# A change to a kernel

A Trainium2 kernel in raw Bass. Each change is traced through the code before it is run; then its result is given, and at the end why.

## The inputs

From the reference program:

~~~python
kernel_name = 'mk_xattn_ffn_d2_seqx_r4_218cd8'
~~~

The reference program's inputs, by name, type and shape:

~~~text
x: float32 [4, 1024, 256]
ctx_1024: float32 [4, 77, 256]
mask_SxS2_bk1: bool [1024, 77]
L0_xattn_W_q: float32 [256, 256]
L0_xattn_b_q: float32 [256]
L0_xattn_W_k: float32 [256, 256]
L0_xattn_b_k: float32 [256]
L0_xattn_W_v: float32 [256, 256]
L0_xattn_b_v: float32 [256]
L0_xattn_W_o: float32 [256, 256]
L0_xattn_b_o: float32 [256]
L0_ffn_Wg: float32 [256, 32]
L0_ffn_W1: float32 [32, 256, 128]
L0_ffn_W2: float32 [32, 128, 256]
L0_ffn_W3: float32 [32, 256, 128]
L0_ffn_Ws1: float32 [256, 256]
L0_ffn_Ws2: float32 [256, 256]
L0_ffn_Ws3: float32 [256, 256]
L1_xattn_Wq: float32 [256, 256]
L1_xattn_bq: float32 [256]
L1_xattn_Wk: float32 [256, 256]
L1_xattn_bk: float32 [256]
L1_xattn_Wv: float32 [256, 256]
L1_xattn_bv: float32 [256]
L1_xattn_We: float32 [256, 256]
L1_xattn_be: float32 [256]
L1_ffn_k0: bool [512, 1024]
L1_ffn_k1: bool [1024, 1024]
L1_ffn_k2: bool [1024, 256]
L1_ffn_s0: float32 []
L1_ffn_s1: float32 []
L1_ffn_s2: float32 []
~~~

## The kernel

This version passes the check below. Parts that the changes do not touch are left out, as marked.

~~~python
import math
from contextlib import ExitStack
import concourse.bass as bass
from concourse import mybir
F32, F32R = mybir.dt.float32, mybir.dt.float32r
BF16, F16 = mybir.dt.bfloat16, mybir.dt.float16
I32, U32, U8 = mybir.dt.int32, mybir.dt.uint32, mybir.dt.uint8
ALU = mybir.AluOpType
ACT = mybir.ActivationFunctionType
X_AXIS = mybir.AxisListType.X
ds = bass.ds
P = 128
BATCH, SEQ, D = 4, 1024, 256
KC = D // P
TOKENS = BATCH * SEQ
TILES = TOKENS // P
MT = 4
MACROS = TILES // MT
MW = MT * P
BT = SEQ // P
HEADS, HD = 16, 16
KEYS, KPAD, KEYW = 77, 80, 78
GROUPS = 4
GROUP = P // GROUPS
# ... lines 25 to 27 left out
VW = HD + 1
# ... lines 29 to 32 left out
EXPERTS, TOPK, HID = 32, 4, 128
CAP = 4 * TOKENS * TOPK // EXPERTS
ETILES = TOKENS * TOPK // P + EXPERTS
AHEAD = 8
REGION = CAP + P
SLOTS = EXPERTS * REGION
ROW = D + 3 * TOPK
# ... lines 40 to 47 stand in the diff
TOP_AT = 4
CONVERT_AT = tuple(range(24, 72, 3)) + tuple(range(100, 124, 3))
SUBTRACT_AT = (92, 94, 96, 98)
# ... lines 51 to 77 left out
    def done(self, ins):
        self.n += 1
        ins.then_inc(self.sem, 1)
        self.eng.wait_ge(self.sem, self.base + self.n)
def build(nc, a, out):
# ... lines 83 to 104 left out
    X = always("X", [P, TILES, D])
    ident = always("ident", [P, P])
    ident_b = always("ident_b", [P, P], BF16)
    ones = always("ones", [P, P])
    ones_b = always("ones_b", [P, P], BF16)
    before = always("before", [P, P], BF16)
# ... lines 111 to 120 left out
    QT = always("QT", [P, KC, TOKENS])
# ... lines 122 to 127 left out
    scale = always("scale", [P, 1])
# ... lines 129 to 131 left out
    class Norm:
        def __init__(self, st, sem=sem):
# ... lines 134 to 148 left out
        def power(self, pool, m, u):
            pool.wait_ge(self.var_ready, m + 1)
            pool.sem_inc(self.held, 1)
            pool.tensor_scalar(self.var[u][:], self.mv[u][:, :, 1], EPS, None, ALU.add).then_inc(self.var_eps, 1)
            pool.wait_ge(self.var_eps, m + 1)
            pool.tensor_tensor(self.rstd[u][:], self.var[u][:], minus_half[:], ALU.pow).then_inc(self.rstd_ready, 1)
# ... lines 155 to 185 left out
    class KeysValues:
        def __init__(self, st, carve, w, psK, psE):
# ... lines 188 to 201 left out
            self.k_in, self.v_in, self.bv_in, self.rows_in, self.k_ready, self.k_done, self.k_out, self.v_done, self.v_out = (
                sem(s) for s in ("k_in", "v_in", "bv_in", "bk_in", "k_ready", "k_done", "k_out", "v_done", "v_out"))
# ... lines 204 to 240 left out
        def values(self, pe):
            pe.wait_ge(self.v_in, 16)
            for b in range(BATCH):
                if b % 2 == 0:
                    pe.wait_ge(self.k_out, b // 2 + 1)
                dst = self.psK[b // 2][0:KEYS, b % 2 * D:(b % 2 + 1) * D]
                for c in range(KC):
                    last = pe.matmul(dst, ctxT[:, c, b * KEYS:(b + 1) * KEYS], self.wv[:, c, :], start=c == 0, stop=c == KC - 1)
                if b % 2:
                    last.then_inc(self.v_done, 1)
        def values_out(self, dve):
            dve.wait_ge(self.vs_blank, 1)
            dve.wait_ge(self.bv_in, 16)
            for h in range(2):
                dve.wait_ge(self.v_done, h + 1)
                dve.tensor_tensor(self.VS[:, 2 * h:2 * h + 2, :, 0:HD],
                                  self.psK[h][0:KEYS, :].rearrange("p (b h v) -> p b h v", b=2, v=HD),
                                  self.bv.rearrange("p (h v) -> p h v", v=HD).unsqueeze(1).to_broadcast(
                                      [KEYS, 2, HEADS, HD]), ALU.add).then_inc(self.v_out, 1)
# ... lines 260 to 277 left out
        def top(self, dve):
# ... lines 279 to 287 left out
        def power(self, dve):
            own = self.own
            dve.wait_ge(self.v_turned, 1)
            own.done(dve.tensor_reduce(self.v_max[:], self.psE[0:1, 0:KEYS], X_AXIS, ALU.max))
            own.done(dve.tensor_scalar(self.v_exp[:], self.v_max[:].bitcast(I32), 23, None, ALU.arith_shift_right))
            own.done(dve.tensor_scalar(self.v_exp[:], self.v_exp[:], 14, None, ALU.max))
            dve.tensor_scalar(self.v_bits[:, 0:1], self.v_exp[:], -1, 267, ALU.mult, ALU.add)
            own.done(dve.tensor_scalar(self.v_bits[:, 1:2], self.v_exp[:], -13, None, ALU.add))
            dve.tensor_scalar(self.v_pair[:].bitcast(I32), self.v_bits[:], 23, None,
                              ALU.logical_shift_left).then_inc(self.v_paired, 1)
        def spread(self, pe):
            pe.wait_ge(self.v_paired, 1)
            pe.matmul(self.psE[:, 0:2], ones[0:1, :], self.v_pair[:], start=True, stop=True).then_inc(self.v_spread, 1)
        def scale(self, dve):
# ... lines 302 to 319 left out
    class Queries:
# ... lines 321 to 336 left out
        def power(self, pool, m):
            if m >= 2:
                pool.wait_ge(self.xn_ready, m - 1)
            pool.wait_ge(self.norm.var_ready, m + 1)
            pool.tensor_scalar(self.shift[m % 2][:], self.norm.mv[m % 2][:, :, 0], -1.0, None, ALU.mult)
            self.norm.power(pool, m, m % 2)
            pool.wait_ge(self.norm.rstd_ready, m + 1)
            pool.tensor_tensor(self.shift[m % 2][:], self.shift[m % 2][:], self.norm.rstd[m % 2][:],
                               ALU.mult).then_inc(self.shift_ready, 1)
# ... lines 346 to 389 left out
    def front(w):
        st = ExitStack()
# ... lines 392 to 398 left out
        kv = KeysValues(st, lambda n, s: space(st, n, s)[:], w, [psK[:, 0], psK[:, 1]], psK[:, 0])
# ... lines 400 to 403 left out
        with nc.Block() as block:
# ... lines 405 to 492 left out
            def _(act):
                for c in range(KC):
                    act.wait_ge(ctx_turned, c + 1)
                    act.activation(ctxT[:, c, :].rearrange("p (b k) -> p b k", k=KEYS),
                                   q.psQ[:, c].rearrange("p (b k) -> p b k", b=BATCH)[:, :, 0:KEYS],
                                   ACT.Copy).then_inc(ctx_out, 1)
# ... lines 499 to 535 left out
        st = ExitStack()
# ... lines 537 to 597 left out
    def attend(w, masked, clear_outputs, load_ahead, tail=None, gate=None):
        st = ExitStack()
# ... lines 600 to 602 left out
        mx = [space(st, "mx", [P, HEADS], F32R) for _ in range(2)]
# ... lines 604 to 609 left out
        psT = [banks(st, "psT", [P, 512]) for _ in range(2)]
        psO = banks(st, "psO", [P, 512])
        psM = banks(st, "psM", [P, 512])
        loaded, padded, scored, max_ready, shifted, expd, turned, hi_out, lo_out = (sem(s) for s in (
            "loaded", "padded", "scored", "max_ready", "shifted", "expd", "turned", "hi_out", "lo_out"))
        pv_done, rden_ready, normed, c_turned, c_out, y_done, added, biased, y_cleared, wo_scaled = (sem(s) for s in (
            "pv_done", "rden_ready", "normed", "c_turned", "c_out", "y_done", "added", "biased", "y_cleared", "wo_scaled"))
        CHUNKS = ((0, 4), (4, 8), (8, PCH))
        NG = len(CHUNKS)
        GW = HG * KEYW
        def ok(t):
            return not isinstance(t, int) or 0 <= t < TILES
        TURNS = []
# ... lines 623 to 629 stand in the diff
                body(t, t % 2)
                beside(t)
        def half(h):
            return psS[:, 2 * h:2 * h + 2, 0:GW].rearrange("p r (j k) -> p r j k", k=KEYW)[:, :, :, 0:KEYS]
        def piece(t, g):
            lo, hi = CHUNKS[g]
# ... lines 636 to 653 stand in the diff
            def _(sp):
                if tail:
# ... lines 656 to 659 left out
                sp.dma_start(bo[:], w["bo"].rearrange("(o n) -> o n", o=1).to_broadcast([P, D])).then_inc(loaded, 16)
                if load_ahead:
                    load_ahead(sp)
                if clear_outputs:
                    y_flat = y_rows.rearrange("(p n) d -> p (n d)", p=P)
                    width, n = zero_row[:].shape[1], 16
                    for i in range(0, TOKENS * TOPK * D // P, n * width):
                        sp.dma_start(y_flat[:, i:i + n * width].rearrange("p (n w) -> p n w", w=width),
                                     zero_row[:].unsqueeze(1).to_broadcast([P, n, width])).then_inc(y_cleared, 16)
                    sp.wait_ge(y_cleared, 16 * (TOKENS * TOPK * D // P // (n * width)))
            @block.gpsimd
# ... lines 671 to 676 stand in the diff
                                       ALU.add).then_inc(biased, 1)
                if tail:
# ... lines 679 to 690 stand in the diff
                    dve.wait_ge(scored, 2 * t + h + 1)
                    if h == 0 and not below(t, 2):
                        dve.wait_ge(shifted, 2 * t - 2)
                    m = mx[u][:, h * HH:(h + 1) * HH].rearrange("p (r j) -> p r j", r=2)
                    dve.tensor_reduce(m, half(h), X_AXIS, ALU.max).then_inc(max_ready, 1)
                def low(t, u, g):
                    lo, hi = CHUNKS[g]
                    dve.wait_ge(hi_out, NG * t + g + 1)
                    if g == 0 and not below(t, 2):
                        dve.wait_ge(pv_done, t - 1)
                    dve.tensor_tensor(PLT[u][:, lo:hi], piece(t, g), PHT[u][:, lo:hi], ALU.subtract).then_inc(lo_out, 1)
                def norm(t, u):
                    dve.wait_ge(pv_done, t + 1)
                    o = psO[:, 0:HEADS * VW].rearrange("p (h v) -> p h v", v=VW)
                    dve.reciprocal(rden[:], o[:, :, HD]).then_inc(rden_ready, 1)
# ... lines 706 to 708 left out
                    dve.tensor_tensor(CX[u][:], o[:, :, 0:HD], rden[:].unsqueeze(2).to_broadcast([P, HEADS, HD]),
                                      ALU.mult).then_inc(normed, 1)
                def residual(t):
                    dve.wait_ge(y_done, t + 1)
                    dve.wait_ge(biased, t + 1)
                    dve.tensor_tensor(X[:, t:t + 1, :], X[:, t:t + 1, :], psM[:, D:2 * D].unsqueeze(1),
# ... lines 715 to 721 stand in the diff
                    if ok(t - 3):
                        dve.wait_ge(added, t - 2)
# ... lines 724 to 739 stand in the diff
                        norm(t - 2, u)
                    if gate:
# ... lines 742 to 757 left out
                dve.tensor_scalar(wo[:], wo[:], v_scale[:, 1:2], None, ALU.mult).then_inc(wo_scaled, 1)
# ... lines 759 to 762 left out
            def _(act):
                def exps(t, u, h):
                    act.wait_ge(shifted, 2 * t + h + 1)
                    if h == 0 and not below(t, 2):
                        act.wait_ge(turned, NG * (t - 1))
                    act.activation(PR[u][:, h * HH:(h + 1) * HH, 0:KEYS].rearrange("p (r j) k -> p r j k", r=2), half(h),
                                   ACT.Exp, scale=SCALE).then_inc(expd, 1)
                def high(t, u, g):
                    lo, hi = CHUNKS[g]
                    act.wait_ge(turned, NG * t + g + 1)
                    if g == 0 and not below(t, 2):
                        act.wait_ge(pv_done, t - 1)
                    act.activation(PHT[u][:, lo:hi], piece(t, g), ACT.Copy).then_inc(hi_out, 1)
                def context_out(t):
# ... lines 777 to 779 left out
                    act.activation(CT[:], psM[:, 0:D].rearrange("p (c q) -> p c q", q=P), ACT.Copy).then_inc(c_out, 1)
                def body(t, u):
# ... lines 782 to 790 left out
                        context_out(t - 2)
                    if gate:
# ... lines 793 to 801 stand in the diff
                act.wait_ge(padded, 2)
                for h in range(2):
                    exps(0, 0, h)
                steady(body, lambda t: tail and tail.scalar(act, t - TILES))
            @block.tensor
            def _(pe):
                def scores(t, u):
# ... lines 809 to 816 left out
                    for c in range(KC):
                        for r in range(GROUPS):
                            rows = slice(r * GROUP, (r + 1) * GROUP)
# ... lines 820 to 824 left out
                def shift(t, u, h):
                    pe.wait_ge(max_ready, 2 * t + h + 1)
                    for r in (2 * h, 2 * h + 1):
                        last = pe.matmul(psS[:, r, 0:GW].rearrange("p (j k) -> p j k", k=KEYW), minus_ident[:],
                                         mx[u][:, r * HG:(r + 1) * HG].unsqueeze(2).to_broadcast([P, HG, KEYW]),
                                         start=False, stop=True, skip_group_check=True)
                    last.then_inc(shifted, 1)
                def turn_probs(t, u, g):
# ... lines 833 to 835 left out
                    lo, hi = CHUNKS[g]
# ... lines 837 to 839 left out
                def values(t, u):
                    b = t // BT
                    if not below(t, 1):
                        pe.wait_ge(normed, t)
                    pe.wait_ge(lo_out, NG * t + NG)
                    for c in range(PCH):
                        for part, vs in ((PHT[u], (V1, V2)), (PLT[u], (V1,))):
                            for v in vs:
                                last = pe.matmul(
                                    psO[:, HEAD0[c] * VW:(HEAD0[c] + 3) * VW], part[:, c], v[:, b, c, :],
                                    start=c == 0 and part is PHT[u] and v is V1,
                                    stop=c == PCH - 1 and part is PLT[u], skip_group_check=True)
                    last.then_inc(pv_done, 1)
                def turn_context(t, u):
                    pe.wait_ge(normed, t + 1)
# ... lines 855 to 867 left out
                def body(t, u):
# ... lines 869 to 875 left out
                    if tail and from_end(t, TILES, 1):
                        tail.tensor(pe, t - TILES)
                    if ok(t + 1):
                        shift(t + 1, 1 - u, 0)
                        shift(t + 1, 1 - u, 1)
                    if ok(t):
                        turn_probs(t, u, 2)
# ... lines 883 to 894 stand in the diff
                        values(t - 1, 1 - u)
# ... lines 896 to 905 stand in the diff
                for t in range(TILES + 3):
                    body(t, t % 2)
        st.close()
    class Gate:
        def __init__(self, st):
            def keep(n):
                return nc.alloc_semaphore(f"gate_{n}")
            in_b1, in_b2 = carver(b1_flat), carver(b2_flat)
            self.rows = [in_b1("rows", [P, MT, ROW]) for _ in range(ROWBUFS - 1)]
            self.rows.append(space(st, "rows", [P, MT, ROW])[:])
            self.prod = in_b1("prod", [P, MT, TOPK, EXPERTS])
# ... lines 917 to 923 stand in the diff
            self.slotf = in_b2("slotf", [P, MT, TOPK])
            self.hot = in_b2("hot", [P, MT, TOPK, EXPERTS // 2]).bitcast(BF16)
            self.two = in_b2("two", [P, MT, 2, EXPERTS // 2]).bitcast(BF16)
            self.chosen = in_b2("chosen", [P, MT, EXPERTS // 2]).bitcast(BF16)
# ... lines 928 to 942 left out
        def due(self, t, k, n):
            m, rest = divmod(t - k, MT)
            return [m] if rest == 0 and 0 <= m < n else []
        def load(self, sp):
            sp.dma_start(self.wg, a["wg"].rearrange("(c p) n -> p c n", p=P)).then_inc(self.wg_in, 16)
            sp.dma_start(self.w1, a["ws1"].rearrange("(c p) n -> p c n", p=P)).then_inc(self.w1_in, 16)
        def recycled(self, eng, m):
            if m >= ROWBUFS:
                eng.wait_ge(self.scattered[m % ROWBUFS], SCATTERS * (m // ROWBUFS))
        def edges(self, pool):
            pool.tensor_scalar(self.name[:], expert_id[:], 1.0, None, ALU.add)
            pool.tensor_scalar(self.base[:], expert_id[:], float(REGION), None, ALU.mult).then_inc(self.based, 1)
            pool.wait_ge(self.based, 1)
            pool.tensor_scalar(self.edge[:], self.base[:], float(CAP), None, ALU.add).then_inc(self.edges_s, 1)
        def power(self, pool, m):
            u = m % 2
            if m >= 2:
                pool.wait_ge(self.xn_ready, 2 * (m - 1))
            pool.wait_ge(self.var_ready, m + 1)
            pool.tensor_scalar(self.off[u][:], self.mv[u][:, :, 0], -1.0, None, ALU.mult)
            pool.tensor_scalar(self.var[u][:], self.mv[u][:, :, 1], EPS, None, ALU.add).then_inc(self.var_eps, 1)
            pool.wait_ge(self.var_eps, m + 1)
# ... lines 965 to 975 stand in the diff
                ).then_inc(self.scattered[m % ROWBUFS], 16)
        def apply(self, act, m, h):
# ... lines 978 to 986 left out
        def turned_out(self, act, m, h, src):
            act.wait_ge(self.turned, 2 * m + h + 1)
            at = m * MW + h * MW // 2
            act.activation(QT[:, :, at:at + MW // 2], src, ACT.Copy).then_inc(self.xt_out, 1)
        def exps(self, act, m):
            act.wait_ge(self.l_shift, m + 1)
# ... lines 993 to 999 stand in the diff
                for i in range(2):
# ... lines 1001 to 1013 stand in the diff
            pe.wait_ge(self.chosen_s, m + 1)
            for t in range(MT + 1):
# ... lines 1016 to 1022 left out
        def stats(self, dve, t):
            m, i = divmod(t, MT)
            last = dve.bn_stats(self.st6[m % 2][:, i, :], X[:, t:t + 1, :])
            if i == MT - 1:
                last.then_inc(self.summed, 1)
                dve.wait_ge(self.summed, m + 1)
                if m >= 2:
                    dve.wait_ge(self.off_ready, m - 1)
# ... lines 1031 to 1056 stand in the diff
            self.own.done(dve.tensor_tensor(
                self.hot, self.rows[m % ROWBUFS][:, :, D:D + TOPK].unsqueeze(3).to_broadcast([P, MT, TOPK, EXPERTS]),
                self.name[:].unsqueeze(1).unsqueeze(1).to_broadcast([P, MT, TOPK, EXPERTS]), ALU.is_equal))
            self.own.done(dve.tensor_tensor(self.two, self.hot[:, :, 0:2, :], self.hot[:, :, 2:4, :], ALU.add))
            dve.tensor_tensor(self.chosen, self.two[:, :, 0, :], self.two[:, :, 1, :], ALU.add).then_inc(self.chosen_s, 1)
        def place(self, dve, m):
# ... lines 1063 to 1065 left out
            dve.tensor_tensor(self.base[:], self.base[:], self.psC[:, MT, :], ALU.add).then_inc(self.ranks_read, 1)
# ... lines 1067 to 1071 left out
        def slots(self, dve, m):
# ... lines 1073 to 1076 left out
            dve.tensor_copy(self.slot_s[m % ROWBUFS][:], self.slotf.rearrange("p t k -> p (t k)")).then_inc(self.slots_s, 1)
    class Tail:
# ... lines 1079 to 1095 left out
        def turn_first(self, pe):
            pe.wait_ge(self.xn_ready, 1)
            turn(pe, self.XN, self.psX).then_inc(self.turned, 1)
    class LastTail(Tail):
# ... lines 1100 to 1103 left out
        def vector(self, dve, t):
            self.statistics(dve, t)
            if t == 0:
                dve.wait_ge(self.x_hi, 1)
                dve.tensor_tensor(self.XL, self.psX, self.XH, ALU.subtract).then_inc(self.x_lo, 1)
        def scalar(self, act, t):
            if t == -1:
                act.wait_ge(self.turned, 1)
                act.activation(self.XH, self.psX, ACT.Copy).then_inc(self.x_hi, 1)
# ... lines 1113 to 1115 left out
    def route(gate, counts, plan_all, own_f, next_w, load_down):
        st = ExitStack()
# ... lines 1118 to 1120 left out
        spread = gate.prod.rearrange("p t k e -> p (t k e)").rearrange("p (k u j) -> p k u j", k=2, u=2)
# ... lines 1122 to 1125 left out
        le, lew = (space(st, n, [P, 2, EXPERTS]) for n in ("le", "lew"))
        ej, sj, aj = (space(st, n, [P, 2]) for n in ("ej", "sj", "aj"))
        psX = banks(st, "psX", [P, KC, MW])
# ... lines 1129 to 1142 stand in the diff
        tails_s, tails_st = sem("tails_ready"), sem("tails_stored")
        own_s, plan_own = sem("own"), sem("plan_own")
        GATED = list(range(GATED_EARLY, MACROS))
        PLAN_AT = len(GATED)
        def bank(m, o, j):
            return (4 * m + 2 * o + j) % 3
        with nc.Block() as block:
            @block.sync
            def _(sp):
# ... lines 1152 to 1156 left out
                def down(m):
                    sp.wait_ge(h_done, (m + 1) * 2 * KC)
# ... lines 1159 to 1169 left out
                for m in range(PLAN_AT, MACROS):
                    down(m)
                sp.wait_ge(tails_st, 16 * EXPERTS)
# ... lines 1173 to 1182 stand in the diff
            def _(dve):
                gate.own = Steps(dve, own_s)
                def plan():
                    own = Steps(dve, plan_own)
                    own.done(dve.scalar_tensor_tensor(out=counts[:], in0=expert_id[:], scalar=-float(REGION), in1=gate.base[:],
                                                      op0=ALU.mult, op1=ALU.add))
                    own.done(dve.tensor_scalar(tails_f, counts[:], float(CAP), None, ALU.min))
                    dve.scalar_tensor_tensor(out=tails[:], in0=expert_id[:], scalar=float(REGION), in1=tails_f,
                                             op0=ALU.mult, op1=ALU.add).then_inc(tails_s, 1)
# ... lines 1192 to 1211 left out
                    for k, v in enumerate((ej, aj)):
                        for u in range(2):
                            last = dve.tensor_scalar(spread[:, k, u, :], ident[:], v[:, u:u + 1], None, ALU.mult)
# ... lines 1215 to 1220 stand in the diff
                    dve.wait_ge(silu_s, m * KC + o + 1)
                    dve.wait_ge(h_done, m * 2 * KC + 2 * o + 2)
                    if m:
                        dve.wait_ge(z_done, 2 * m)
                    dve.tensor_tensor(HS[:, o], SG[:, o], psH[bank(m, o, 1)][:], ALU.mult).then_inc(hs_s, 1)
                def add_shared(m):
                    for h in range(2):
                        dve.wait_ge(z_done, m * 2 + h + 1)
# ... lines 1229 to 1242 stand in the diff
                    if b == TOP_AT + 1:
                        kv.scale(dve)
                    hidden(b, 0)
# ... lines 1246 to 1248 left out
                    if b < PLAN_AT:
                        gate.place(dve, GATED[b])
# ... lines 1251 to 1262 stand in the diff
                add_shared(MACROS - 1)
            @block.scalar
            def _(act):
                def silu(m, o):
                    act.wait_ge(h_done, m * 2 * KC + 2 * o + 1)
# ... lines 1268 to 1270 left out
                def rest_out(m):
                    act.wait_ge(gate.turned, 2 * m + 2)
                    act.activation(QT[:, :, m * MW:(m + 1) * MW], psX[:], ACT.Copy).then_inc(gate.xt_out, 2)
# ... lines 1274 to 1276 left out
                for b in range(MACROS):
                    if b < PLAN_AT:
                        gate.exps(act, GATED[b])
# ... lines 1280 to 1293 stand in the diff
                def up(m, o):
                    for j, (w, loaded) in enumerate(((w1, gate.w1_in), (w3, w3_in))):
# ... lines 1296 to 1305 left out
                        last.then_inc(h_done, 1)
                def rest_in(m):
                    pe.wait_ge(gate.l_shift, GATED[m - TURNED_EARLY] + 1)
                    for h in range(2):
                        gate.turn(pe, m, h, psX[:, :, h * MW // 2:(h + 1) * MW // 2])
# ... lines 1311 to 1317 stand in the diff
                    for t in range(MT):
                        for c in range(KC):
                            last = pe.matmul(psZ[t // 2][:, t % 2, :], HS[:, c, t * P:(t + 1) * P], w2[:, c, :],
                                             start=c == 0, stop=c == KC - 1)
# ... lines 1322 to 1337 stand in the diff
                    if b == TOP_AT:
                        pe.wait_ge(plan_read, 1)
                        kv.turn_top(pe)
# ... lines 1341 to 1353 stand in the diff
    def experts(W13, W2, w_loaded, plan_all, own_f, binary):
        st = ExitStack()
        XG = space(st, "XG", [P, AHEAD, ROW])
        mine = [space(st, "mine", [P, HALF, TOPK]) for _ in range(2)]
        both = [space(st, "both", [P, HALF, 2, TOPK]) for _ in range(2)]
# ... lines 1359 to 1365 left out
        psX = [banks(st, "psX", [P, KC, P]) for _ in range(2)]
        psH = [banks(st, "psH", [P, 2 * HID]) for _ in range(2)]
        psT = [banks(st, "psT", [P, P]) for _ in range(2)]
        psY = [banks(st, "psY", [P, D]) for _ in range(2)]
        turned, xt_out, h_done, silu_s, h_out, h_turned, ht_out, y_done, y_out = (sem(s) for s in (
# ... lines 1371 to 1377 left out
        with nc.Block() as block:
# ... lines 1379 to 1398 left out
            def _(pool):
                def body(j, u, g):
                    pool.wait_ge(y_out, j + 1)
                    pool.indirect_dma_start(
                        y_rows[:, :], bass.IndirectOffsetOnAxis(ap=pair[u // HALF][:, u % HALF:u % HALF + 1], axis=0),
                        YB[u][:], None, bounds_check=TOKENS * TOPK - 1, oob_is_err=False).then_inc(stored[u], 16)
# ... lines 1405 to 1407 left out
            def _(act):
                def turned_out(j, v):
                    act.wait_ge(turned, j + 1)
                    if not below(j, 2):
                        act.wait_ge(h_done, j - 1)
                    act.activation(XT[v][:], psX[v][:], ACT.Copy).then_inc(xt_out, 1)
                turned_out(0, 0)
                turned_out(1, 1)
                def body(j, u, g):
                    act.wait_ge(h_done, j + 1)
# ... lines 1418 to 1427 left out
            def _(dve):
                own = Steps(dve, meta_own, META_STEPS)
                def meta(j, h, g):
                    rows = XG[:, h * HALF:(h + 1) * HALF, :]
# ... lines 1432 to 1445 left out
                def y_store(j, u, g):
# ... lines 1447 to 1449 left out
                    dve.tensor_scalar(YB[u][:], psY[u % 2][:], to_gate[u // HALF][:, u % HALF, 1:2], None,
                                      ALU.mult).then_inc(y_out, 1)
                def body(j, u, g):
                    if u % HALF == 2:
                        meta(j - 2, u // HALF, g)
                    if not below(j, 1):
# ... lines 1456 to 1459 left out
                        dve.tensor_copy(HT[v][:], psT[v][:]).then_inc(ht_out, 1)
# ... lines 1461 to 1463 left out
                    dve.tensor_tensor(HB[u % 2][:], SG[u % 2][:], psH[u % 2][:, HID:], ALU.mult).then_inc(h_out, 1)
# ... lines 1465 to 1473 left out
                dve.tensor_copy(HT[1][:], psT[1][:]).then_inc(ht_out, 1)
# ... lines 1475 to 1477 left out
            def _(pe):
# ... lines 1479 to 1491 left out
                def up(j, v, e):
# ... lines 1493 to 1498 left out
                    last.then_inc(h_done, 1)
                def turn_h(j, v):
# ... lines 1501 to 1503 left out
                    pe.transpose(psT[v][:], HB[v][:], ident[:]).then_inc(h_turned, 1)
# ... lines 1505 to 1585 left out
    def ffn(norm, XN, XH, XL, W0, W1, W2, scale):
        st = ExitStack()
        H = [[space(st, "H", [P, FC, MW], F16) for _ in range(2)] for _ in range(2)]
        OUT = [space(st, "OUT", [P, MT, D]) for _ in range(2)]
        psX = banks(st, "psX", [P, KC, MW])
        psA = [banks(st, "psA", [P, MW]) for _ in range(4)]
        psB = banks(st, "psB", [P, MT, D])
        xn_ready, turned, x_hi, x_lo, done, hi, lo, summed, final = (sem(n) for n in (
# ... lines 1594 to 1596 left out
        TURN_AT, SPLIT_AT = 2, 4
# ... lines 1598 to 1737 left out
        gate = Gate(gating)
        attend(layer0, True, True, load_up, gate=gate)
# ... lines 1740 to 1746 left out
        last = ExitStack()
# ... lines 1748 to 1782 left out
~~~

## The check

Each version is built for the chip and then run in the instruction-level simulator with its race detector on. The run must end, and the outputs must be finite and agree with the reference within bounds. A version can fail by a data race, a semaphore race, a deadlock, NaN or inf, wrong values, a read of memory that it has not written, or a refusal by the build. The simulator fills memory that was never written with NaN and refuses most reads of bytes that still belong to an earlier tile.

## Change 1, to the kernel above

~~~diff
--- before.py
+++ after.py
@@ -40,8 +40,11 @@
 NOWHERE = 2.0 ** 15
 ROWBUFS = 4
 SCATTERS = 16 * MT * TOPK
-GATED_EARLY, SCATTERED_EARLY, TURNED_EARLY = 5, 4, 7
-TURN_AT, LOGITS_AT, PICK_AT, RANKS_AT = 8, 10, 12, 16
+GATED_EARLY, SCATTERED_EARLY, TURNED_EARLY = 6, 4, 7
+CUT = 6
+TURN_AT, LOGITS_AT, PICK_AT, RANKS_AT, SCATTER_AT = 8, 9, 11, 13, 15
+STEPS = 7
+KEYS_AT = 1
 HALF = AHEAD // 2
 LOADS = 8
 GBUFS = 3
@@ -623,7 +626,8 @@
         for t in range(TILES + 3):
             TURNS += [(t, g) for g in range(NG) if t < TILES]
             if gate:
-                TURNS += [(gate, m, h) for h in range(2) for m in gate.due(t, TURN_AT + h, TURNED_EARLY)]
+                TURNS += [(gate, m, h) for m in gate.due(t, TURN_AT, TURNED_EARLY) for h in range(2)]
+                TURNS += [(gate, m, "logits") for m in gate.due(t, LOGITS_AT, GATED_EARLY)]
         ORDER = {key: i for i, key in enumerate(TURNS)}
         def steady(body, beside):
             for t in range(TILES + 3):
@@ -636,18 +640,21 @@
             return psT[ORDER[t, g] % 2][:, 0:(hi - lo) * P].rearrange("p (c q) -> p c q", q=P)
         def rows_piece(m, h):
             return psT[ORDER[gate, m, h] % 2][:].rearrange("p (c q) -> p c q", c=KC)
+        def logits_piece(m):
+            return psT[ORDER[gate, m, "logits"] % 2][:, 0:MT * EXPERTS].rearrange("p (t e) -> p t e", e=EXPERTS)
         def bank_free(pe, key):
             i = ORDER[key]
             if i >= 2:
                 earlier = TURNS[i - 2]
-                if earlier[0] is gate:
+                if earlier[2:] == ("logits",):
+                    pe.wait_ge(gate.l_shift, earlier[1] + 1)
+                elif earlier[0] is gate:
                     pe.wait_ge(gate.xt_out, 2 * earlier[1] + earlier[2] + 1)
                 else:
                     pe.wait_ge(lo_out, NG * earlier[0] + earlier[1] + 1)
         if tail:
             tail.join(added, psS)
         if gate:
-            gate.psL = psO[:, HEADS * VW:HEADS * VW + MT * EXPERTS].rearrange("p (t e) -> p t e", e=EXPERTS)
             gate.psC = psO[:, HEADS * VW:HEADS * VW + (MT + 1) * EXPERTS].rearrange("p (t e) -> p t e", e=EXPERTS)
         with nc.Block() as block:
             @block.sync
@@ -671,6 +678,8 @@
             def _(pool):
                 for u in range(2):
                     pool.memset(PR[u][:, :, KEYS:KPAD], 0.0).then_inc(padded, 1)
+                if gate:
+                    gate.edges(pool)
                 pool.wait_ge(loaded, 32)
                 for t in range(TILES):
                     pool.tensor_tensor(X[:, t:t + 1, :], X[:, t:t + 1, :], bo[:].unsqueeze(1),
@@ -679,12 +688,18 @@
                     for t in range(-4, 3):
                         tail.gpsimd(pool, t)
                 if gate:
-                    gate.edges(pool)
-                    for m in range(MT):
+                    for m in range(MT - 1):
                         gate.power(pool, m)
+                    def in_step(t, j):
+                        if j == 0:
+                            pool.wait_ge(normed, min(t - 1, TILES))
+                        else:
+                            pool.wait_ge(lo_out, min(NG * t + j, NG * TILES))
                     for m in range(SCATTERED_EARLY):
-                        gate.scatter(pool, m)
-                        gate.power(pool, m + MT)
+                        gate.scatter(pool, m, 0, MT * TOPK, lambda i: in_step(m * MT + SCATTER_AT + i // MT, i % MT))
+                        gate.power(pool, m + MT - 1)
+                    gate.scatter(pool, SCATTERED_EARLY, 0, CUT, lambda i: in_step(
+                        SCATTERED_EARLY * MT + SCATTER_AT + i // MT, i % MT))
             @block.vector
             def _(dve):
                 def maximum(t, u, h):
@@ -715,7 +730,7 @@
                                       ALU.add).then_inc(added, 1)
                 def gate_reads(t):
                     for m in gate.due(t, LOGITS_AT + 1, GATED_EARLY):
-                        gate.shift(dve, m)
+                        gate.shift(dve, m, logits_piece(m))
                     for m in gate.due(t, RANKS_AT + 1, GATED_EARLY):
                         gate.place(dve, m)
                 def gate_steps(t):
@@ -724,16 +739,13 @@
                         gate.stats(dve, t - 3)
                     for m in gate.due(t, PICK_AT, GATED_EARLY):
                         gate.pick(dve, m)
-                    for m in gate.due(t, PICK_AT + 1, GATED_EARLY):
                         gate.index(dve, m)
                     for m in gate.due(t, RANKS_AT - 1, GATED_EARLY):
                         gate.mark(dve, m)
-                    for m in gate.due(t, RANKS_AT + 2, GATED_EARLY):
+                    for m in gate.due(t, RANKS_AT + 1, GATED_EARLY):
                         gate.slots(dve, m)
                 def body(t, u):
                     if gate:
-                        for m in gate.due(t, LOGITS_AT + 1, GATED_EARLY):
-                            dve.wait_ge(gate.l_done, m + 1)
                         for m in gate.due(t, RANKS_AT + 1, GATED_EARLY):
                             dve.wait_ge(gate.c_done, m + 1)
                     if ok(t - 2):
@@ -793,9 +805,9 @@
                         for m in gate.due(t, LOGITS_AT + 1, GATED_EARLY):
                             gate.exps(act, m)
                         for h in range(2):
-                            for m in gate.due(t, TURN_AT + h, TURNED_EARLY):
+                            for m in gate.due(t, TURN_AT, TURNED_EARLY):
                                 gate.turned_out(act, m, h, rows_piece(m, h))
-                            for m in gate.due(t, TURN_AT - 1 + h, TURNED_EARLY):
+                            for m in gate.due(t, TURN_AT - 1, TURNED_EARLY):
                                 gate.apply(act, m, h)
                         for m in gate.due(t, PICK_AT + 1, GATED_EARLY):
                             gate.tops(act, m)
@@ -883,12 +895,10 @@
                     if ok(t - 2):
                         turn_context(t - 2, u)
                     if gate:
-                        for h in range(2):
-                            for m in gate.due(t, TURN_AT + h, TURNED_EARLY):
+                        for m in gate.due(t, TURN_AT, TURNED_EARLY):
+                            for h in range(2):
                                 bank_free(pe, (gate, m, h))
                                 gate.turn(pe, m, h, rows_piece(m, h))
-                        for m in gate.due(t, LOGITS_AT + 1, GATED_EARLY):
-                            pe.wait_ge(gate.l_shift, m + 1)
                         for m in gate.due(t, RANKS_AT + 1, GATED_EARLY):
                             pe.wait_ge(gate.ranks_read, m + 1)
                     if ok(t - 1):
@@ -896,10 +906,11 @@
                     if gate:
                         if t >= TILES + 1:
                             pe.wait_ge(normed, TILES)
-                        for m in gate.due(t, LOGITS_AT, GATED_EARLY):
-                            gate.logits(pe, m)
                         for m in gate.due(t, RANKS_AT, GATED_EARLY):
                             gate.ranks(pe, m)
+                        for m in gate.due(t, LOGITS_AT, GATED_EARLY):
+                            bank_free(pe, (gate, m, "logits"))
+                            gate.logits(pe, m, logits_piece(m))
                 scores(0, 0)
                 for h in range(2):
                     shift(0, 0, h)
@@ -917,7 +928,7 @@
             self.pos, self.pen = (in_b1(n, [P, MT, EXPERTS]) for n in ("pos", "pen"))
             self.tails_f, self.ntile = (in_b1(n, [P, EXPERTS]) for n in ("tails_f", "ntile"))
             self.wg = in_b2("wg", [P, KC, EXPERTS])
-            self.dl, self.el, self.sc = (in_b2(n, [P, MT, EXPERTS]) for n in ("dl", "el", "sc"))
+            self.dl, self.el = (in_b2(n, [P, MT, EXPERTS]) for n in ("dl", "el"))
             self.mx, self.sm, self.rs = (in_b2(n, [P, MT]) for n in ("mx", "sm", "rs"))
             self.top = in_b2("top", [P, MT, 8])
             self.idx = in_b2("idx", [P, MT, 8], U32)
@@ -965,11 +976,12 @@
             pool.tensor_tensor(self.rstd[u][:], self.var[u][:], minus_half[:], ALU.pow).then_inc(self.rstd_ready, 1)
             pool.wait_ge(self.rstd_ready, m + 1)
             pool.tensor_tensor(self.off[u][:], self.off[u][:], self.rstd[u][:], ALU.mult).then_inc(self.off_ready, 1)
-        def scatter(self, pool, m):
+        def scatter(self, pool, m, lo, hi, in_step):
             pool.wait_ge(self.xn_ready, 2 * m + 2)
             pool.wait_ge(self.top_out, m + 1)
             pool.wait_ge(self.slots_s, m + 1)
-            for i in range(MT * TOPK):
+            for i in range(lo, hi):
+                in_step(i)
                 pool.indirect_dma_start(
                     x_rows[:, :], bass.IndirectOffsetOnAxis(ap=self.slot_s[m % ROWBUFS][:, i:i + 1], axis=0),
                     self.rows[m % ROWBUFS][:, i // TOPK, :], None, bounds_check=SLOTS - 1, oob_is_err=False,
@@ -993,7 +1005,10 @@
             act.activation(self.el, self.dl, ACT.Exp).then_inc(self.l_exp, 1)
         def tops(self, act, m):
             act.wait_ge(self.topped, m + 1)
-            act.activation(self.rows[m % ROWBUFS][:, :, D + 2 * TOPK:], self.top[:, :, 0:TOPK], ACT.Copy).then_inc(self.top_out, 1)
+            for t in range(MT):
+                last = act.activation(self.rows[m % ROWBUFS][:, t, D + 2 * TOPK:], self.top[:, t, 0:TOPK], ACT.Identity,
+                                      scale=self.rs[:, t:t + 1])
+            last.then_inc(self.top_out, 1)
         def turn(self, pe, m, h, dst):
             pe.wait_ge(self.xn_ready, 2 * m + h + 1)
             for c in range(KC):
@@ -1001,13 +1016,13 @@
                     last = pe.transpose(dst[:, c, i * P:(i + 1) * P],
                                         self.rows[m % ROWBUFS][:, 2 * h + i, c * P:(c + 1) * P], ident[:])
             last.then_inc(self.turned, 1)
-        def logits(self, pe, m):
+        def logits(self, pe, m, psL):
             if m == 0:
                 pe.wait_ge(self.wg_in, 16)
             pe.wait_ge(self.xt_out, 2 * m + 2)
             for t in range(MT):
                 for c in range(KC):
-                    last = pe.matmul(self.psL[:, t, :], QT[:, c, (m * MT + t) * P:(m * MT + t + 1) * P], self.wg[:, c, :],
+                    last = pe.matmul(psL[:, t, :], QT[:, c, (m * MT + t) * P:(m * MT + t + 1) * P], self.wg[:, c, :],
                                      start=c == 0, stop=c == KC - 1)
             last.then_inc(self.l_done, 1)
         def ranks(self, pe, m):
@@ -1031,26 +1046,25 @@
                 for j in range(MT):
                     last = dve.bn_aggr(self.mv[m % 2][:, j, :], self.st6[m % 2][:, j, :])
                 last.then_inc(self.var_ready, 1)
-        def shift(self, dve, m):
+        def shift(self, dve, m, psL):
             dve.wait_ge(self.l_done, m + 1)
-            self.own.done(dve.tensor_reduce(self.mx, self.psL, X_AXIS, ALU.max))
-            dve.tensor_tensor(self.dl, self.psL, self.mx.unsqueeze(2).to_broadcast([P, MT, EXPERTS]),
+            self.own.done(dve.tensor_reduce(self.mx, psL, X_AXIS, ALU.max))
+            dve.tensor_tensor(self.dl, psL, self.mx.unsqueeze(2).to_broadcast([P, MT, EXPERTS]),
                               ALU.subtract).then_inc(self.l_shift, 1)
         def pick(self, dve, m):
             dve.wait_ge(self.l_exp, m + 1)
-            self.own.done(dve.tensor_reduce(self.sm, self.el, X_AXIS, ALU.add))
-            self.own.done(dve.reciprocal(self.rs, self.sm))
-            self.own.done(dve.tensor_tensor(self.sc, self.el, self.rs.unsqueeze(2).to_broadcast([P, MT, EXPERTS]), ALU.mult))
             if m:
                 dve.wait_ge(self.top_out, m)
+            self.own.done(dve.tensor_reduce(self.sm, self.el, X_AXIS, ALU.add))
+            dve.reciprocal(self.rs, self.sm)
             for t in range(MT):
-                last = dve.max(self.top[:, t, :], self.sc[:, t, :])
+                last = dve.max(self.top[:, t, :], self.el[:, t, :])
             last.then_inc(self.topped, 1)
         def index(self, dve, m):
             dve.wait_ge(self.topped, m + 1)
             self.recycled(dve, m)
             for t in range(MT):
-                last = dve.max_index(self.idx[:, t, :], self.top[:, t, :], self.sc[:, t, :])
+                last = dve.max_index(self.idx[:, t, :], self.top[:, t, :], self.el[:, t, :])
             self.own.done(last)
             self.own.done(dve.tensor_scalar(self.rows[m % ROWBUFS][:, :, D:D + TOPK], self.idx[:, :, 0:TOPK], 1.0, None, ALU.add))
         def mark(self, dve, m):
@@ -1129,14 +1143,14 @@
         psH = [banks(st, "psH", [P, MW]) for _ in range(3)]
         psZ = [banks(st, "psZ", [P, 2, D]) for _ in range(2)]
         psR = banks(st, "psR", [P, 512])
-        gate.psL = psX[:, 0, 0:MT * EXPERTS].rearrange("p (t e) -> p t e", e=EXPERTS)
+        psL = psX[:, 0, 0:MT * EXPERTS].rearrange("p (t e) -> p t e", e=EXPERTS)
         gate.psC = psR[:, 0:(MT + 1) * EXPERTS].rearrange("p (t e) -> p t e", e=EXPERTS)
         early_flat = space(st, "early", [P, 3 * KC * D + KC * BATCH * KEYS])[:]
         early, third = carver(early_flat), carver(early_flat)
         late = carver(space(st, "late", [P, BATCH * HEADS * VW + BATCH * PCH * VW + KC])[:])
         homes = dict(wk=early, wv=early, WK=early, KT=early, VS=late, VR=late, VC=third, bk=late,
                      bv=carver(plan_all[:].rearrange("p k j -> p (k j)").bitcast(F32)))
-        kv = KeysValues(st, lambda n, s: homes[n](n, s), next_w, [z[:].rearrange("p t d -> p (t d)") for z in psZ],
+        kv = KeysValues(st, lambda n, s: homes[n](n, s), next_w, [psX[:, 0], psX[:, 1]],
                         psR[:, 384:512])
         h_done, silu_s, hs_s, z_done, z_added, w2_in, plan_s, plan_spread, plan_read, w3_in = (
             sem(s) for s in ("h_done", "silu", "hs", "z_done", "z_added", "w2_in", "plan_ready", "plan_spread", "plan_read", "w3_in"))
@@ -1173,10 +1187,16 @@
             @block.gpsimd
             def _(pool):
                 kv.blanks(pool)
+                def in_step(n):
+                    b, j = divmod(n, STEPS)
+                    if j in (0, 1, 4, 5):
+                        pool.wait_ge(h_done, min(4 * b + (1, 2, 0, 0, 3, 4)[j], 4 * MACROS))
+                    elif j in (2, 3) and b:
+                        pool.wait_ge(z_done, 2 * b + j - 3)
+                gate.power(pool, MACROS - 1)
                 for m in range(SCATTERED_EARLY, MACROS):
-                    if m + MT < MACROS and m > SCATTERED_EARLY:
-                        gate.power(pool, m + MT)
-                    gate.scatter(pool, m)
+                    first = CUT if m == SCATTERED_EARLY else 0
+                    gate.scatter(pool, m, first, MT * TOPK, lambda i: in_step((m - SCATTERED_EARLY) * MT * TOPK + i - CUT))
                 for b in range(ROWBUFS):
                     pool.wait_ge(gate.scattered[b], SCATTERS * len(range(b, MACROS, ROWBUFS)))
             @block.vector
@@ -1215,6 +1235,7 @@
                     last.then_inc(plan_s, 1)
                 def plan_out():
                     dve.wait_ge(plan_spread, 1)
+                    dve.wait_ge(kv.v_out, 2)
                     dve.tensor_copy(plan_all[:], psR[:].rearrange("p (k j) -> p k j", k=2))
                     dve.tensor_scalar(own_f[:], psR[:, 0:ETILES], 1.0, None, ALU.add).then_inc(plan_read, 1)
                 def hidden(m, o):
@@ -1229,14 +1250,14 @@
                         x = X[:, ds(m * MT + 2 * h, 2), :]
                         dve.tensor_tensor(x, x, psZ[h][:], ALU.add).then_inc(z_added, 1)
                 def body(b):
-                    if b == 1:
-                        kv.values_out(dve)
                     if b < PLAN_AT:
-                        gate.shift(dve, GATED[b])
+                        gate.shift(dve, GATED[b], psL)
                         gate.pick(dve, GATED[b])
                         gate.index(dve, GATED[b])
                         gate.mark(dve, GATED[b])
-                    if b == PLAN_AT:
+                    if b == KEYS_AT + 2:
+                        kv.values_out(dve)
+                    if b == PLAN_AT + 1:
                         plan_out()
                     if b == TOP_AT:
                         kv.power(dve)
@@ -1251,12 +1272,13 @@
                         gate.slots(dve, GATED[b])
                     if b == PLAN_AT - 1:
                         plan()
-                    if b == 1:
+                    if b == KEYS_AT + 1:
                         kv.place_keys(dve)
+                    if b == KEYS_AT + 2:
                         kv.top(dve)
-                    if b == TOP_AT:
+                    if b == TOP_AT + 2:
                         kv.place_values(dve)
-                    if b == TOP_AT + 1:
+                    if b == TOP_AT + 3:
                         kv.low(dve)
                 for b in range(MACROS):
                     body(b)
@@ -1280,14 +1302,14 @@
                     silu(b, 0)
                     if b < PLAN_AT:
                         gate.tops(act, GATED[b])
-                    if b == 0:
+                    if b == KEYS_AT:
                         kv.permute(act)
                     silu(b, 1)
                     if b + TURNED_EARLY < MACROS:
                         rest_out(b + TURNED_EARLY)
-                    if b == 0:
+                    if b == KEYS_AT:
                         kv.keys_out(act)
-                    if b == TOP_AT + 1:
+                    if b == TOP_AT + 2:
                         kv.high(act)
             @block.tensor
             def _(pe):
@@ -1311,7 +1333,6 @@
                 def shared_out(m):
                     if m == 0:
                         pe.wait_ge(w2_in, 16)
-                        pe.wait_ge(kv.v_out, 2)
                     else:
                         pe.wait_ge(z_added, m * 2)
                     pe.wait_ge(hs_s, m * KC + KC)
@@ -1322,16 +1343,10 @@
                         if t % 2:
                             last.then_inc(z_done, 1)
                 for b in range(MACROS):
-                    if b == 1:
-                        kv.values(pe)
                     if b < PLAN_AT:
                         if b:
                             pe.wait_ge(gate.l_shift, GATED[b])
-                        gate.logits(pe, GATED[b])
-                    if b == PLAN_AT:
-                        pe.wait_ge(plan_s, 1)
-                        pe.matmul(psR[:], ones[:], spread.rearrange("p k u j -> p (k u j)"), start=True,
-                                  stop=True).then_inc(plan_spread, 1)
+                        gate.logits(pe, GATED[b], psL)
                     up(b, 0)
                     if b:
                         shared_out(b - 1)
@@ -1341,13 +1356,20 @@
                     if b == TOP_AT + 1:
                         kv.spread(pe)
                     up(b, 1)
+                    if b == KEYS_AT + 1:
+                        kv.values(pe)
                     if b + TURNED_EARLY < MACROS:
                         rest_in(b + TURNED_EARLY)
                     if b < PLAN_AT:
                         if b:
                             pe.wait_ge(gate.ranks_read, GATED[b])
                         gate.ranks(pe, GATED[b])
-                    if b == 0:
+                    if b == PLAN_AT:
+                        pe.wait_ge(plan_s, 1)
+                        pe.matmul(psR[:], ones[:], spread.rearrange("p k u j -> p (k u j)"), start=True,
+                                  stop=True).then_inc(plan_spread, 1)
+                    if b == KEYS_AT:
+                        pe.wait_ge(gate.l_shift, MACROS)
                         kv.keys(pe)
                 shared_out(MACROS - 1)
         st.close()
~~~

### Trace

1. Hunks in order.
   - Constants: GATED_EARLY 5→6, TURN/LOGITS/PICK/RANKS 8/9/11/13, new SCATTER_AT 15, CUT 6, STEPS 7, KEYS_AT 1.
   - TURNS, `bank_free`: both row turns in one step; logits take a psT bank instead of psO.
   - attend gpsimd: `edges` earlier, powers 0..2 then m+3, scatters paced by `normed`/`lo_out`, six DMAs of scatter 4.
   - attend vector, scalar, tensor: psO waits for logits removed, index and slots a step earlier, logits last.
   - Gate: `sc` gone; `scatter(lo, hi, in_step)`; `tops` multiplies by `rs`; `logits`/`shift` take psL; `pick`, `index` read `el`.
   - route: psK moves from psZ to psX; gpsimd runs power 7 and paced scatters; values, placing, high and low move later, plan matmul and `plan_out` only relative to `PLAN_AT`; shared_out loses `v_out`.

2. Ranges. TILES = 32, MACROS = 8, attend bodies run t = 0..34. The turn of m=6 is at t=32, logits m=5 at 29, pick and index at 31, tops and mark at 32, ranks at 33, place and slots at 34. Every job falls inside the loop. The route gates GATED = [6, 7], PLAN_AT = 2, so no macro is skipped.

3. psT rotation. Around t=8 the list is (8,0),(8,1),(8,2),(g,0,0),(g,0,1), then (9,0),(9,1),(9,2),logits 0, then (10,0),(10,1). PE issues the gate turns after `turn_probs(t, u, 2)` and logits at the body's end, matching the list.
   - (g,0,1) waits `lo_out` for (8,2). Does ACT block before feeding it? The diff shows the ACT body ending with `tops`, so the highs stand before `turned_out`. No cycle there.
   - (9,0) and (9,1) wait `xt_out` 1 and 2, both from ACT body 8.
   - Logits 0 waits (9,1)'s `lo_out` and `xt_out` 2.
   - (10,1) follows logits in its bank; `earlier[2:] == ("logits",)` selects `l_shift` 1. DVE gives that in `shift`, after both PSUM reads.

4. Could step 3's last wait close a cycle? It needs `gate_reads(10)` to run before low(10,1) on DVE. The lines after `norm(t - 2, u)` / `if gate:` are left out. `norm(8)` needs only values from PE body 9, and a read directly after it would be free; the printed lines show no cycle, and the hidden position is the remaining uncertainty.

5. psO. Logits no longer write it, so the removed waits have nothing to guard. Ranks still do: DVE waits `c_done` at RANKS_AT + 1 before norm, PE waits `ranks_read` before values. At t=33 PE first waits `normed` 32, supplied by norm(31) in DVE body 33. The bank is never shared between PE and DVE at once.

6. Softmax change. `reciprocal(self.rs, self.sm)` follows `own.done` on sm. It carries no increment, but four `max` follow it and the last raises `topped`; the Trainium skill says VectorE is strict FIFO, so `topped` covers it for ACT. Is rs overwritten while ACT still reads it? pick(m) waits `top_out` m before its first write. `el` is rewritten by exps(m+1) only after `l_shift` m+2, which DVE raises after index(m). The new operand `rs[:, t:t+1]` is a [P,1] SBUF scale, legal for ScalarE. Dividing by a positive row sum keeps the order, so indices from `el` agree and stored weights equal el·rs.

7. gpsimd in attend. Power 2 needs stats at t=14. Scatter 0 needs `slots_s` 1 (t=14); its DMAs run at steps 15..18, the last waiting `lo_out` 57, which low(18,2) gives. Then power 3 serves apply(3) at t=19. Middle: scatter 1 ends at step 22, power 4 serves apply(4) at 23. Last: scatter 3 ends at step 30 (`lo_out` 93), power 6 serves apply(6) at 31. Scatter 4 uses steps 31 and 32: `normed` 30, `lo_out` 94, 95, 96, `normed` 31, and `min(97, 96)` = 96. All are reachable. stats(7) at t=34 waits `off_ready` 6, power 5, done after scatter 2.

8. Row reuse. index(4) at t=27 waits scattered[0] ≥ 256 = 16·16, all from scatter 0. Could scatter 4's increments meet that wait instead? They are issued only after `slots_s` 5, which comes after index(4). In total scattered[0] reaches 512, the final wait.

9. Power 7 in route. Its `var_ready` 8 comes at t=34; it waits `xn_ready` 12, given by applies 0..5. It runs before the route scatters, so apply(7) is not held by them. Powers: 0..2, 3..6, 7: eight, as `off_ready` requires.

10. Route pacing. n is 0..9 for m=4, then 10..25, 26..41, 42..57. For n=57, b=8, j=1, `min(34, 32)` = 32 = all of `h_done`. The largest `z_done` is at n=52 (b=7, j=3): 14 of 16. Compute waits for rows 6 and 7 only need scatters 2 and 3, already issued. No loop forms.

11. psX as logits, turn and key bank. b=0: logits 6; rest_in(7) waits `l_shift` 7. b=1: logits 7 waits `xt_out` 16, thus ACT's copy. Keys wait `l_shift` 8, so shift(7) has read. ACT keys_out in b=1; PE values in b=2 wait `k_out` per half; DVE values_out in b=3 waits `v_done`. Nothing later writes psX. psZ is then shared by nobody, so dropping `v_out` from shared_out is sound.
    - Banks: psX 2, psH 3, psZ 2, psR 1 = 8.

12. plan. DVE plan ends b=1; PE's psR matmul ends b=2, after ranks(7) was read (`plan_s` follows place on DVE). plan_out at b=3 overwrites plan_all, home of bv; values_out stands earlier in body 3 and `dve.wait_ge(kv.v_out, 2)` confirms it. turn_top at b=4 waits `plan_read` before touching psE in psR.
    - `spread` is read after up(2,1), while `down(2)` itself waits for `h_done` 12. Could that DMA overwrite gate.prod? Its body and destination are left out; the verdict cannot rest on it.

13. Key and value tail. place_keys b=2 follows keys_out b=1; top b=3 follows values_out; power b=4, scale b=5, place_values b=6, ACT high at the end of b=6, DVE low b=7. Each producer precedes its consumer, and b=7 is still inside the loop. `VC` lies over wk, wv, WK and part of KT; wv's last read (values, b=2) is behind `v_done`, waited in b=3 before top.

14. Weighing. Nothing printed shows a fault. The riskiest new access is the logits in the rotating psT bank, closed by `pe.wait_ge(gate.l_shift, earlier[1] + 1)`; next is bv under plan_all, closed by the `v_out` wait. Residual risk is a cycle through the hidden place of `gate_reads`, or an SP load over `spread`. The forecast is that the version passes.

Verdict before the run: it passes the check (chance of passing: 80 in 100).

### Result

The version passed the check. It also gave the right result on a Trainium2 chip.

## Why change 1 passed

A near version failed with a data race:

~~~text
RaceCondition: Single-core race (core 0)
WRITE(plan_all_122) without proper synchronization with prior op WRITE(plan_all_122) that updates bv_in_210 to 16, but this WRITE only waited on bv_in_210 >= 0 since its last clear or decrement (8 increments before that are not counted). The prior op is SDMA packets on HWDGE queue of SP (qSPDynamicHW) engines 0,1,2,3,4,5,6,7,8,9,10 (#50 on engine 0).
Prior Instruction I-5310 :  SP DMACopy out=[dt.float32@plan_all_122_set:[[512, 77], [1, 256]]] in=[dt.float32@in_l1_bv_set:[[0, 77], [1, 256]]] queue=qSPDynamicHW mode=Copy oob_is_err=True cce_op=AluOpType.bypass single_packet=False ant_dge_precooked=True  update:S[bv_in_210]+=16
[cut]
~~~

From that version to this one:

~~~diff
--- before.py
+++ after.py
@@ -679,4 +679,6 @@
                 for u in range(2):
                     pool.memset(PR[u][:, :, KEYS:KPAD], 0.0).then_inc(padded, 1)
+                if gate:
+                    gate.edges(pool)
                 pool.wait_ge(loaded, 32)
                 for t in range(TILES):
@@ -687,5 +689,4 @@
                         tail.gpsimd(pool, t)
                 if gate:
-                    gate.edges(pool)
                     for m in range(MT - 1):
                         gate.power(pool, m)
@@ -1190,5 +1191,5 @@
                     b, j = divmod(n, STEPS)
                     if j in (0, 1, 4, 5):
-                        pool.wait_ge(h_done, 4 * b + (1, 2, 0, 0, 3, 4)[j])
+                        pool.wait_ge(h_done, min(4 * b + (1, 2, 0, 0, 3, 4)[j], 4 * MACROS))
                     elif j in (2, 3) and b:
                         pool.wait_ge(z_done, 2 * b + j - 3)
@@ -1235,4 +1236,5 @@
                 def plan_out():
                     dve.wait_ge(plan_spread, 1)
+                    dve.wait_ge(kv.v_out, 2)
                     dve.tensor_copy(plan_all[:], psR[:].rearrange("p (k j) -> p k j", k=2))
                     dve.tensor_scalar(own_f[:], psR[:, 0:ETILES], 1.0, None, ALU.add).then_inc(plan_read, 1)
@@ -1254,4 +1256,6 @@
                         gate.index(dve, GATED[b])
                         gate.mark(dve, GATED[b])
+                    if b == KEYS_AT + 2:
+                        kv.values_out(dve)
                     if b == PLAN_AT + 1:
                         plan_out()
@@ -1271,6 +1275,5 @@
                     if b == KEYS_AT + 1:
                         kv.place_keys(dve)
-                    if b == TOP_AT - 1:
-                        kv.values_out(dve)
+                    if b == KEYS_AT + 2:
                         kv.top(dve)
                     if b == TOP_AT + 2:
~~~

`bv` is carved out of `plan_all`, so the load of the bias and `plan_out` write the same bytes. The easiest break is to let `plan_out` run first. Here body 3 (`b == KEYS_AT + 2`) calls `kv.values_out(dve)` before `plan_out()` (`b == PLAN_AT + 1`). `values_out` contains `dve.wait_ge(self.bv_in, 16)`, reads `self.bv` and raises `v_out` twice. `dve.wait_ge(kv.v_out, 2)` then holds the `plan_all` copy behind both the load and the reads.

The near version called `values_out` at the end of body 3 (`b == TOP_AT - 1`), after `plan_out`, which waited only for `plan_spread`. The message shows just this: I-5310, the SP load of `in_l1_bv` into `plan_all_122`, raises `bv_in_210` by 16, and a later write of `plan_all` had waited for 0. The second instruction is cut off; it is likely `dve.tensor_copy(plan_all[:], ...)`. By code order `values_out` would also have added plan data as the bias (not run).

The deciding rule is the message's: the write must be ordered after the load that raises `bv_in`, here by the wait in `values_out`. The Trainium skill's DMA page adds that only the full 16 means the data has landed.

The near version's uncapped `h_done` wait reaches 34 at n = 57, against 32 increments, a hang by count (not run); `min(..., 4 * MACROS)` removes it here.

The trace in hindsight. The forecast was right. Step 12 decided it: `plan_all` is the home of `bv`, and `values_out` precedes `plan_out`, confirmed by the `v_out` wait. It did not quote the `bv_in` wait inside `values_out`, the one the near version's message names. Step 10 closed a second difference, 34 capped to 32; the third, `gate.edges(pool)` moved ahead of the bias adds, is only listed in step 1. Steps 3 and 4 rested on left-out parts of the ACT and DVE bodies, step 12 on the hidden body of `down`, and step 13 on the left-out bodies of the key and value steps. The pass shows no deadlock from the place of `gate_reads` and no race reported on `spread` in the simulator; the chip run gave the right result, which shows no more than that run.

To carry over. When a step that writes a buffer is moved and another tensor is carved from that buffer, check that the writer waits both for the DMA that loads the carved tensor and for its last reader. When a pacing formula runs past the last macro, compare its largest wait with the total increments.
